# A change to a kernel

A Trainium2 kernel in Tile for eight cores. Each change is traced through the code before it is run; then its result is given, and at the end why.

## The reference

~~~python
import numpy as np
import jax
import jax.numpy as jnp
def _softmax(x, axis=-1):
    return jax.nn.softmax(x, axis=axis)
def _gelu(x):
    return jax.nn.gelu(x, approximate=True)
def _silu(x):
    return jax.nn.silu(x)
def _sigmoid(x):
    return jax.nn.sigmoid(x)
def _layernorm(x, axis=-1, eps=1e-05):
    m = jnp.mean(x, axis=axis, keepdims=True)
    v = jnp.var(x, axis=axis, keepdims=True)
    return (x - m) / jnp.sqrt(v + eps)
def _scatter_add(tgt, idx, src, axis=0):
    return tgt.at[idx].add(src)
def _segment_sum(src, seg, n):
    return jax.ops.segment_sum(src, seg, n)
kernel_name = 'mk_recurrent_d1_jaxref_r8_1de646'
def setup_float32(seed: int=0):
    np.random.seed(seed)
    _w = jnp.asarray
    def _L0_attn_setup():
        import jax, jax.numpy as jnp
        import numpy as np
        import math
        B, S, D, H = (4, 256, 128, 16)
        DK = D // H
        key = jax.random.key(0)
        ks = jax.random.split(key, 5)
        scale = 1.0 / math.sqrt(D)
        return {'x': jax.random.normal(ks[0], (B, S, D), dtype=jnp.float32), 'Wv': jax.random.normal(ks[1], (D, D), dtype=jnp.float32) * scale, 'bv': jax.random.normal(ks[2], (D,), dtype=jnp.float32) * scale, 'Wo': jax.random.normal(ks[3], (D, D), dtype=jnp.float32) * scale, 'bo': jax.random.normal(ks[4], (D,), dtype=jnp.float32) * scale}
    _L0_attn_in = _L0_attn_setup()
    def _L0_ffn_setup():
        import jax, jax.numpy as jnp
        import numpy as np
        E = 8
        TOP_K = 2
        LN_EPS = 1e-05
        def _layernorm(x, g, b):
            mu = jnp.mean(x, axis=-1, keepdims=True)
            var = jnp.var(x, axis=-1, keepdims=True)
            return (x - mu) * jax.lax.rsqrt(var + LN_EPS) * g + b
        key = jax.random.key(0)
        ks = jax.random.split(key, 4)
        B, T, H, HF = (4, 256, 128, 256)
        s_in = 1.0 / np.sqrt(H)
        s_hid = 1.0 / np.sqrt(HF)
        return {'x': jax.random.normal(ks[0], (B, T, H), dtype=jnp.float32), 'ln_g': jnp.ones((H,), dtype=jnp.float32), 'ln_b': jnp.zeros((H,), dtype=jnp.float32), 'rW': jax.random.normal(ks[1], (H, E), dtype=jnp.float32) * s_in, 'rb': jnp.zeros((E,), dtype=jnp.float32), 'W1': jax.random.normal(ks[2], (E, H, HF), dtype=jnp.float32) * s_in, 'b1': jnp.zeros((E, HF), dtype=jnp.float32), 'W2': jax.random.normal(ks[3], (E, HF, H), dtype=jnp.float32) * s_hid, 'b2': jnp.zeros((E, H), dtype=jnp.float32)}
    _L0_ffn_in = _L0_ffn_setup()
    _d = {'L0_attn_x': _L0_attn_in['x'], 'L0_attn_Wv': _L0_attn_in['Wv'], 'L0_attn_bv': _L0_attn_in['bv'], 'L0_attn_Wo': _L0_attn_in['Wo'], 'L0_attn_bo': _L0_attn_in['bo'], 'L0_ffn_ln_g': _L0_ffn_in['ln_g'], 'L0_ffn_ln_b': _L0_ffn_in['ln_b'], 'L0_ffn_rW': _L0_ffn_in['rW'], 'L0_ffn_rb': _L0_ffn_in['rb'], 'L0_ffn_W1': _L0_ffn_in['W1'], 'L0_ffn_b1': _L0_ffn_in['b1'], 'L0_ffn_W2': _L0_ffn_in['W2'], 'L0_ffn_b2': _L0_ffn_in['b2']}
    _x0 = _d['L0_attn_x']
    _d['L0_attn_x'] = jax.random.normal(jax.random.fold_in(jax.random.key(0), 1), (4, 1024, 128), dtype=_x0.dtype)
    del _x0
    return _d
def reference_float32(L0_attn_x, L0_attn_Wv, L0_attn_bv, L0_attn_Wo, L0_attn_bo, L0_ffn_ln_g, L0_ffn_ln_b, L0_ffn_rW, L0_ffn_rb, L0_ffn_W1, L0_ffn_b1, L0_ffn_W2, L0_ffn_b2):
    def _L0_attn_ref(x, Wv, bv, Wo, bo):
        import jax, jax.numpy as jnp
        import numpy as np
        import math
        B, S, D, H = (4, 256, 128, 16)
        DK = D // H
        b, s, d = x.shape
        h, dk = (H, DK)
        p = jnp.einsum('bsd,ed->bse', x, Wv) + bv
        p = p.reshape(b, s, h, dk).transpose(0, 2, 1, 3)
        q = k = v = p
        scores = jnp.einsum('bhqd,bhkd->bhqk', q, k) / math.sqrt(dk)
        attn = jax.nn.softmax(scores, axis=-1)
        out = jnp.einsum('bhqk,bhkd->bhqd', attn, v)
        out = out.reshape(b, s, h * dk)
        return jnp.einsum('bsd,ed->bse', out, Wo) + bo
    def _L0_ffn_ref(x, ln_g, ln_b, rW, rb, W1, b1, W2, b2):
        import jax, jax.numpy as jnp
        import numpy as np
        E = 8
        TOP_K = 2
        LN_EPS = 1e-05
        def _layernorm(x, g, b):
            mu = jnp.mean(x, axis=-1, keepdims=True)
            var = jnp.var(x, axis=-1, keepdims=True)
            return (x - mu) * jax.lax.rsqrt(var + LN_EPS) * g + b
        z = _layernorm(x, ln_g, ln_b)
        logits = jnp.einsum('bth,he->bte', z, rW) + rb
        probs = jax.nn.softmax(logits, axis=-1)
        topv, topi = jax.lax.top_k(probs, TOP_K)
        mask = jnp.sum(jax.nn.one_hot(topi, E, dtype=probs.dtype) * topv[..., None], axis=-2)
        denom = jnp.maximum(jnp.sum(mask, axis=-1, keepdims=True), 1e-08)
        w = mask / denom
        hid = jax.nn.gelu(jnp.einsum('bth,ehf->btef', z, W1) + b1, approximate=False)
        outs = jnp.einsum('btef,efh->bteh', hid, W2) + b2
        mixed = jnp.sum(outs * w[..., None], axis=2)
        return x + mixed
    x = L0_attn_x
    xn = _layernorm(x, axis=-1)
    s = _L0_attn_ref(xn, L0_attn_Wv, L0_attn_bv, L0_attn_Wo, L0_attn_bo)
    g = _silu(_L0_ffn_ref(xn, L0_ffn_ln_g, L0_ffn_ln_b, L0_ffn_rW, L0_ffn_rb, L0_ffn_W1, L0_ffn_b1, L0_ffn_W2, L0_ffn_b2))
    x = x + s * g
    return x
_drawn_inputs = setup_float32
def setup_float32(seed=0):
    import zlib
    import numpy as np
    out = dict(_drawn_inputs(seed))
    spreads = {'L0_ffn_ln_g': (1.0, 0.2),
     'L0_ffn_ln_b': (0.0, 0.1),
     'L0_ffn_rb': (0.0, 0.1),
     'L0_ffn_b1': (0.0, 0.292),
     'L0_ffn_b2': (0.0, 0.1)}
    factors = {}
    for name, (base, spread) in spreads.items():
        noise = np.random.default_rng([zlib.crc32(name.encode()), seed]).standard_normal(out[name].shape)
        drawn = base * np.exp(spread * noise) if base else spread * noise
        out[name] = jnp.asarray(drawn.astype(out[name].dtype))
    for name, factor in factors.items():
        out[name] = (out[name] * factor).astype(out[name].dtype)
    return out
def setup_inputs():
    return {k: jnp.asarray(v).astype(jnp.bfloat16) for k, v in setup_float32(0).items()}
def reference(**inputs):
    out = reference_float32(**{k: v.astype(jnp.float32) for k, v in inputs.items()})
    return jax.tree.map(lambda v: v.astype(jnp.bfloat16), out)
~~~

## The kernel

This version passes the check below.

~~~python
import contextlib
import math
import concourse.bass as bass
from concourse import masks, mybir
from concourse.libnrt import (
    PhysicalAddress,
    get_dma_mask_from_physical,
    logical_to_physical_core_id,
)
from concourse.kernels.custom_comms.operand import DstId, remote_transfer
BF = mybir.dt.bfloat16
F32 = mybir.dt.float32
U32 = mybir.dt.uint32
AF = mybir.ActivationFunctionType
ALU = mybir.AluOpType
AX = mybir.AxisListType
ENG = mybir.EngineType
NODE = 128
EPS = 1e-5
SCALE = 1.0 / math.sqrt(8.0)
SHIFT = 40.0
SAFE = 110.0
_LO = [[(0, 0, 4)], [(1, 1, 3), (3, 3, 1)]]
_HI = [[(0, 4, 4)], [(1, 4, 4)], [(2, 4, 4)], [(3, 4, 4)]]
_MID = [[(2, 2, 2), (6, 6, 2)]]
_END = [[(4, 4, 4)], [(5, 5, 3), (7, 7, 1)]]
ORDER = [_LO + _HI + _MID + _END, _LO[:1] + _HI + _LO[1:] + _END + _MID]
NSTEP = 9
SLOTS = [(1, 0), (2, 0), (3, 0), (4, 0), (5, 0), (6, 0), (7, 0), (5, 1), (6, 1), (7, 1)]
NROWS = [1, 4, 4, 4, 4, 4, 4, 1, 4, 4]
def input_shard_spec():
    return {
        "L0_attn_x": (("core_a", "core_b"), None, None),
        "L0_attn_Wv": ("hbm", None),
        "L0_attn_bv": ("hbm",),
    }
def _phys(logical, parity):
    return logical_to_physical_core_id(logical, parity, trn_type="TRN2")
def _same_map():
    return all(_phys(c, 0) == _phys(c, 1) for c in range(NODE))
def _mask(ps, pd, n, taken=0):
    free = get_dma_mask_from_physical(ps, pd) & ~taken
    mine = [e for e in range(16) if free >> e & 1][:n]
    assert len(mine) == n
    return sum(1 << e for e in mine)
def _send(arm, rank, src, dst, sem, n, taken=0):
    lg = arm.logical % NODE
    pd = _phys(lg - lg % 8 + rank, arm.node_id_4 & 1)
    mask = _mask(arm.pa.phys, pd, n, taken)
    pa = PhysicalAddress.from_phys(pd)
    return (
        remote_transfer(
            dst_ids=[DstId(rid=pa.rid, pnc=pa.pnc)],
            dma_engine_mask=mask,
            remote_sem=sem,
            src=src,
            dst=dst,
        ),
        mask,
    )
def kernel(tc, ins, outs):
    nc = tc.nc
    out = outs[0]
    arms_n = NODE if _same_map() else 4 * NODE
    x = ins["L0_attn_x"]
    W1, W2 = ins["L0_ffn_W1"], ins["L0_ffn_W2"]
    Wo = ins["L0_attn_Wo"]
    with (
        tc.sbuf_pool(name="sb", bufs=1) as sb,
        tc.sbuf_pool(name="eb", bufs=16) as eb,
        tc.sbuf_pool(name="hb", bufs=6) as hbp,
        tc.psum_pool(name="ps", bufs=3) as ps,
        tc.psum_pool(name="pa", bufs=1) as pacc,
        tc.manual_schedule(engines={ENG.PE, ENG.Activation, ENG.DVE, ENG.Pool, ENG.SP}),
    ):
        V, G, A, P = nc.vector, nc.gpsimd, nc.scalar, nc.tensor
        def S(dtype=F32):
            return ps.tile([128, 1024 if dtype == F32 else 2048], dtype, tag="S", name="S")
        def bankA(shape, dtype=F32):
            return pacc.tile(shape, dtype, tag="A", name="bA")
        def bankB(shape, dtype=F32):
            return pacc.tile(shape, dtype, tag="B", name="bB")
        x_sb = sb.tile([128, 8, 128], BF, name="x_sb")
        for g, eng in ((0, nc.sync), (1, A)):
            eng.dma_start(
                out=x_sb[:, 4 * g : 4 * g + 4, :],
                in_=x[0, 512 * g : 512 * g + 512, :].rearrange("(p t) d -> p t d", t=4),
            )
        wv_sb = sb.tile([64, 128], BF, name="wv_sb")
        nc.sync.dma_start(out=wv_sb[:], in_=ins["L0_attn_Wv"][:, :])
        epsb = sb.tile([128, 1], F32, name="epsb")
        rows = sb.tile([32, 128], BF, name="rows")
        V.memset(rows[:], 0.0)
        V.memset(epsb[:], EPS)
        warm = sb.tile([128, 1], F32, name="warm")
        bv = ins["L0_attn_bv"]
        for q in range(2):
            A.dma_start(
                out=rows[q : q + 1, :].rearrange("o (j c) -> o j c", j=4)[:, :, 0:8],
                in_=bv[32 * q : 32 * q + 32].rearrange("(o j k) -> o j k", o=1, j=4),
            )
        A.activation(warm[:], epsb[:], AF.Sqrt)
        nc.sync.dma_start(out=rows[2:18, :], in_=ins["L0_ffn_b1"][:, :].rearrange("e (u f) -> (e u) f", u=2))
        nc.sync.dma_start(out=rows[18:19, :], in_=ins["L0_ffn_ln_g"][:].rearrange("(o d) -> o d", o=1))
        nc.sync.dma_start(out=rows[19:20, :], in_=ins["L0_ffn_ln_b"][:].rearrange("(o d) -> o d", o=1))
        bvb = sb.tile([128, 64], BF, name="bvb")
        nc.sync.dma_start(out=bvb[:], in_=bv[:].partition_broadcast(128))
        wo_sb = sb.tile([128, 128], BF, name="wo_sb")
        rw_sb = sb.tile([128, 8], BF, name="rw_sb")
        rbb = sb.tile([128, 8], BF, name="rbb")
        bob = sb.tile([128, 128], BF, name="bob")
        b2_sb = sb.tile([8, 128], BF, name="b2_sb")
        w1_sb = sb.tile([128, 8, 256], BF, name="w1_sb")
        w2_sb = sb.tile([128, 8, 2, 128], BF, name="w2_sb")
        nc.sync.dma_start(out=rw_sb[:], in_=ins["L0_ffn_rW"][:, :])
        nc.sync.dma_start(out=rbb[:], in_=ins["L0_ffn_rb"][:].partition_broadcast(128))
        nc.sync.dma_start(out=wo_sb[:], in_=Wo[:, :])
        nc.sync.dma_start(out=bob[:], in_=ins["L0_attn_bo"][:].partition_broadcast(128))
        nc.sync.dma_start(out=b2_sb[:], in_=ins["L0_ffn_b2"][:, :])
        ident = sb.tile([128, 128], BF, name="ident")
        masks.make_identity(nc, ident[:])
        wvp = sb.tile([128, 2, 4, 32], BF, name="wvp")
        V.memset(wvp[:], 0.0)
        zero = sb.tile([128, 288], BF, name="zero")
        V.memset(zero[:], 0.0)
        eps2 = sb.tile([128, 1], F32, name="eps2")
        V.memset(eps2[:], EPS * EPS)
        wsel = sb.tile([128, 4, 224], BF, name="wsel")
        V.memset(wsel[:], 0.0)
        vaug = sb.tile([128, 8, 8, 9], BF, name="vaug")
        V.memset(vaug[:], 1.0)
        pid = G.partition_id()
        own0 = (pid % 2) * 4
        vbd_t = sb.tile([128, 28 * 4 * 72], BF, name="vbd")
        G.memset(vbd_t[:].bitcast(U32), 0)
        vbd = vbd_t[:].rearrange("p (a b j h k) -> p a b j h k", a=4, b=4, h=8, k=9)
        identf = sb.tile([128, 128], F32, name="identf")
        Ts, Tp = [], []
        for pr in range(4):
            T_t = sb.tile([128, 2 * 40 * 128], BF, name=f"T{pr}")
            Ts.append(T_t[:].rearrange("p (h s n e) -> p h s e n", h=2, n=128, e=2))
            Tp.append(T_t[:].bitcast(U32).rearrange("p (h s i c) -> p h s i c", h=2, i=4, c=32))
        def clear(pr):
            for s0 in (2, 16):
                G.memset(Tp[pr][:, :, s0 : s0 + 4, 2:4, :], 0)
        st = sb.tile([128, 8, 6], F32, name="st")
        mv = sb.tile([128, 8, 2], F32, name="mv")
        sd = sb.tile([128, 8, 2], F32, name="sd")
        mr = sb.tile([128, 8, 2], F32, name="mr")
        xn = sb.tile([128, 8, 128], BF, name="xn")
        xT = sb.tile([128, 1024], BF, name="xT")
        cols = sb.tile([128, 32], F32, name="cols")
        wvT = sb.tile([128, 64], BF, name="wvT")
        def bn(lo, hi):
            for i in range(lo, hi):
                V.bn_stats(st[:, i, :], x_sb[:, i, :])
        def aggr(lo, hi):
            for i in range(lo, hi):
                V.bn_aggr(mv[:, i, :], st[:, i, :])
            A.activation(sd[:, lo:hi, 0:1], mv[:, lo:hi, 1:2], AF.Sqrt, bias=epsb[:])
            A.activation(sd[:, lo:hi, 1:2], mv[:, lo:hi, 1:2], AF.Sqrt, scale=1.0 + EPS, bias=eps2[:])
        def norm(eng, i):
            eng.tensor_scalar(
                xn[:, i, :], x_sb[:, i, :], mv[:, i, 0:1], mr[:, i, 0:1], op0=ALU.subtract, op1=ALU.mult
            )
        pt = S(BF)
        pw = bankB([128, 96], BF)
        P.transpose(pw[:, 0:64], wv_sb[:], ident[0:64, 0:64])
        A.copy(wvp[:, :, :, 0:8], pw[:, 0:64].rearrange("p (q j k) -> p q j k", q=2, j=4))
        bn(0, 4)
        aggr(0, 4)
        A.copy(wvT[:], pw[:, 0:64])
        P.transpose(pw[:, 64:96], rows[:], ident[0:32, 0:32])
        A.copy(cols[:], pw[:, 64:96])
        bn(4, 8)
        V.reciprocal(mr[:, 0:4, 0:1], sd[:, 0:4, 0:1])
        aggr(4, 8)
        A.activation(warm[:], sd[:, 7, 0:1], AF.Exp, scale=0.0)
        for i, eng in enumerate((V, V, V, G)):
            norm(eng, i)
        for i in range(4):
            P.transpose(pt[:, 128 * i : 128 * i + 128], xn[:, i, :], ident[:])
        V.tensor_copy(xT[:, 0:512], pt[:, 0:512])
        V.reciprocal(mr[:, 4:8, 0:1], sd[:, 4:8, 0:1])
        V.reciprocal(mr[:, :, 1:2], sd[:, :, 1:2])
        norm(V, 4)
        norm(V, 5)
        pTa = sb.tile([128, 2048], BF, name="pTa")
        pT = [pTa[:, 0:1024], pTa[:, 1024:2048]]
        def proj(dst, q, c):
            P.matmul(
                dst,
                lhsT=wvp[:, q, :, :].rearrange("p j k -> p (j k)"),
                rhs=xT[:, 512 * c : 512 * c + 512],
                start=True,
                stop=True,
            )
        pp = bankA([128, 512])
        proj(pp[:], 0, 0)
        A.activation(pT[0][:, 0:512], pp[:], AF.Identity, bias=cols[:, 0:1])
        norm(V, 6)
        norm(V, 7)
        def second_half():
            ptB = bankB([128, 512], BF)
            for i in range(4):
                P.transpose(ptB[:, 128 * i : 128 * i + 128], xn[:, 4 + i, :], ident[:])
            V.tensor_copy(xT[:, 512:1024], ptB[:])
        def project_b(q, c, t):
            proj(t[:], q, c)
            V.tensor_scalar(
                pT[q][:, 512 * c : 512 * c + 512], t[:], cols[:, q : q + 1], None, op0=ALU.add
            )
        x_own = sb.tile([128, 4, 128], BF, name="x_own")
        mro = sb.tile([128, 4, 3], F32, name="mro")
        xno = sb.tile([128, 4, 128], F32, name="xno")
        zh = sb.tile([128, 4, 128], F32, name="zh")
        xnh = sb.tile([128, 4, 128], BF, name="xnh")
        zT = sb.tile([128, 512], F32, name="zT")
        zTb = sb.tile([128, 512], BF, name="zTb")
        zlo = sb.tile([128, 512], BF, name="zlo")
        wT = sb.tile([8, 512], BF, name="wT")
        wdr = nc.dram_tensor("wdr", [8, 512], BF)
        wb = sb.tile([128, 8, 512], BF, name="wb")
        woT = sb.tile([128, 128], BF, name="woT")
        fin = [sb.tile([128, 8, 256], BF, name=f"fin{c}") for c in range(2)]
        o_tok = sb.tile([128, 8, 8, 8], BF, name="o_tok")
        oT = sb.tile([128, 8, 2, 32], BF, name="oT")
        R = {}
        Es = {}
        def scores(n):
            q, s = divmod(n, NSTEP)
            tiles = [S(), S()]
            for j in range(4):
                o = 512 * (j % 2)
                for i, j0, w in ORDER[q][s]:
                    P.matmul(
                        tiles[j // 2][:, o : o + 128 * w],
                        lhsT=pT[q][32 * j : 32 * j + 8, 128 * i : 128 * i + 128],
                        rhs=pT[q][32 * j : 32 * j + 8, 128 * j0 : 128 * (j0 + w)],
                        start=True,
                        stop=True,
                        tile_position=(32 * j, 0),
                    )
                    o += 128 * w
            return tiles
        def exps(n, tiles):
            q, s = divmod(n, NSTEP)
            for pr in range(2):
                E = eb.tile([128, 1024], BF, tag="E", name="E")
                Es[n, pr] = E
                A.activation(E[:], tiles[pr][:], AF.Exp, scale=SCALE, bias=-SHIFT)
        def flips(n):
            q, s = divmod(n, NSTEP)
            for pr in range(2):
                E = Es[n, pr][:].bitcast(U32).rearrange("p (h n c) -> p h n c", h=2, c=32)
                o = 0
                for i, j0, w in ORDER[q][s]:
                    skip = 1 if j0 == i else 0
                    if w > skip:
                        slot = SLOTS.index((j0 + skip, i // 4))
                        V.transpose(
                            Tp[2 * q + pr][:, :, 2 * slot : 2 * (slot + w - skip), i % 4, :],
                            E[:, :, 2 * (o + skip) : 2 * (o + w), :],
                        )
                    o += w
        acc = {}
        def open_acc(q, which):
            t = (bankA if which == "A" else bankB)([128, 4, 8, 9])
            P.matmul(
                t[:].rearrange("p a b c -> p (a b c)"), lhsT=ident[:], rhs=zero[:],
                start=True, stop=False, skip_group_check=True,
            )
            acc[q, which] = t
        def av(n):
            q, s = divmod(n, NSTEP)
            accA = acc[q, "A"]
            for hq in range(4):
                E, o = Es[n, hq // 2], 0
                for i, j0, w in ORDER[q][s]:
                    for j in range(j0, j0 + w):
                        P.matmul(
                            accA[:, hq, j, :],
                            lhsT=E[:, 512 * (hq % 2) + o : 512 * (hq % 2) + o + 128],
                            rhs=vaug[:, i, 4 * q + hq, :],
                            start=False,
                            stop=False,
                            skip_group_check=True,
                        )
                        o += 128
        def low(q, slot, heads=range(4)):
            j, gi = SLOTS[slot]
            nr = NROWS[slot]
            accB = acc[q, "B"][:].rearrange("p h (g a) k -> p h g a k", g=2)
            for hq in heads:
                for b in range(4):
                    P.matmul(
                        accB[0 : 32 * nr, hq, gi, :, :],
                        lhsT=Ts[2 * q + hq // 2][:, hq % 2, 2 * slot + b // 2, b % 2, 0 : 32 * nr],
                        rhs=vbd[:, :, b, j - 1, 4 * q + hq, :],
                        start=False,
                        stop=False,
                        skip_group_check=True,
                    )
        asb = sb.tile([128, 4, 8, 9], F32, name="asb")
        bsb = sb.tile([128, 4, 2, 4, 9], BF, name="bsb")
        bpm = sb.tile([128, 4, 2, 4, 9], BF, name="bpm")
        def spill_a():
            V.tensor_copy(asb[:], acc[0, "A"][:])
        def spill_b(q):
            V.tensor_copy(bsb[:].rearrange("p a g h k -> p h g a k"), acc[q, "B"][:].rearrange("p h (g a) k -> p h g a k", g=2))
        bdr = nc.dram_tensor("bdr", [128, 288], BF)
        def permute():
            nc.sync.dma_start(out=bdr[:, :], in_=bsb[:].rearrange("p a g h k -> p (a g h k)"))
            for a in range(4):
                nc.sync.dma_start(
                    out=bpm[32 * a : 32 * a + 32, :, :, :, :].rearrange("c i g h k -> c i (g h k)"),
                    in_=bdr[:, :].rearrange("(i c) (a n) -> a c i n", i=4, a=4)[a],
                )
        def join():
            V.tensor_tensor(
                asb[:].rearrange("p h (g i) k -> p h g i k", g=2),
                asb[:].rearrange("p h (g i) k -> p h g i k", g=2),
                bpm[:].rearrange("p i g h k -> p h g i k"),
                op=ALU.add,
            )
        def merge(q):
            accA = acc[q, "A"]
            for gi in range(2):
                for i in range(4):
                    for a in range(4):
                        P.matmul(
                            accA[:, :, 4 * gi + i, :],
                            lhsT=wsel[:, i, 96 - 32 * a : 224 - 32 * a],
                            rhs=bsb[:, a, gi, :, :],
                            start=False,
                            stop=False,
                            skip_group_check=True,
                        )
        def normalise(q):
            src = asb if q == 0 else acc[1, "A"]
            rec = sb.tile([128, 4, 8, 1], F32, name=f"rec{q}")
            V.reciprocal(rec[:], src[:, :, :, 8:9])
            V.tensor_tensor(
                o_tok[:, 4 * q : 4 * q + 4, :, :],
                src[:, :, :, 0:8],
                rec[:].to_broadcast([128, 4, 8, 8]),
                op=ALU.mult,
            )
        def turn():
            po = R["po"] = bankA([64, 8, 128], BF)
            for h in range(8):
                P.transpose(po[:, h, :], o_tok[:, h, :, :].rearrange("p i k -> p (i k)"), ident[:])
        def turned(g):
            for m in range(4):
                V.tensor_copy(
                    oT[32 * m : 32 * m + 32, :, g, :],
                    R["po"][32 * g : 32 * g + 32, :, :].rearrange("k h (x m) -> k h m x", m=4)[:, :, m, :],
                )
        def b48(ap):
            return ap.to_broadcast([128, 4, 8])
        def own_norm():
            G.tensor_copy(mro[:, :, 0:1], mv[:, bass.ds(own0, 4), 0:1])
            G.tensor_copy(mro[:, :, 1:3], mr[:, bass.ds(own0, 4), :])
            G.tensor_copy(x_own[:], x_sb[:, bass.ds(own0, 4), :])
            for t in range(4):
                G.tensor_scalar(
                    zh[:, t, :], x_own[:, t, :], mro[:, t, 0:1], mro[:, t, 2:3], op0=ALU.subtract, op1=ALU.mult
                )
        def own_rest():
            for t in range(4):
                G.tensor_scalar(
                    xno[:, t, :], x_own[:, t, :], mro[:, t, 0:1], mro[:, t, 1:2], op0=ALU.subtract, op1=ALU.mult
                )
            G.tensor_copy(xnh[:], xno[:])
        def late_loads():
            nc.sync.dma_start(out=w1_sb[:], in_=W1[:, :, :].rearrange("e d f -> d e f"))
            nc.sync.dma_start(out=w2_sb[:], in_=W2[:, :, :].rearrange("e (u f) h -> f e u h", u=2))
        vdr = nc.dram_tensor("vdr", [128, 504], BF)
        def spread_v():
            nc.sync.dma_start(out=vdr[:, :], in_=vaug[:, 1:8, :, :].rearrange("p j h k -> p (j h k)"))
            for a in range(4):
                nc.sync.dma_start(
                    out=vbd_t[32 * a : 32 * a + 32, 2016 * a : 2016 * a + 2016].rearrange(
                        "m (u n) -> m u n", u=2
                    ),
                    in_=vdr[:, :].rearrange("(u m e) n -> m u (e n)", u=2, e=2),
                )
        def route_z():
            pz = bankB([128, 512])
            for t in range(4):
                P.transpose(pz[:, 128 * t : 128 * t + 128], zh[:, t, :], identf[:])
            V.tensor_scalar(zT[:], pz[:], cols[:, 18:19], cols[:, 19:20], op0=ALU.mult, op1=ALU.add)
            G.tensor_copy(zTb[:], zT[:])
            G.tensor_tensor(zlo[:], zT[:], zTb[:], op=ALU.subtract)
        def route_logits():
            pl = bankB([128, 4, 8])
            for t in range(4):
                c = slice(128 * t, 128 * t + 128)
                P.matmul(pl[:, t, :], lhsT=zTb[:, c], rhs=rw_sb[:], start=True, stop=False)
                P.matmul(pl[:, t, :], lhsT=zlo[:, c], rhs=rw_sb[:], start=False, stop=True)
            lg = R["lg"] = sb.tile([128, 4, 8], F32, name="lg")
            V.tensor_tensor(
                lg[:], pl[:], b48(rbb[:].rearrange("p (o e) -> p o e", o=1)), op=ALU.add
            )
            m = R["m"] = sb.tile([128, 4, 1], F32, name="m")
            V.tensor_reduce(m[:], lg[:], axis=AX.X, op=ALU.max)
            V.tensor_tensor(lg[:], lg[:], b48(m[:]), op=ALU.subtract)
        sq = xno[:].rearrange("p t (n k) -> p (t n) k", k=8)
        over = sb.tile([128, 1], BF, name="over")
        flag = sb.tile([1, 1], mybir.dt.int32, name="flag")
        def check_rows():
            vv = vaug[:, :, :, 0:8].rearrange("p i h k -> p (i h) k")
            G.tensor_tensor(sq, vv, vv, op=ALU.mult)
            for w in (4, 2, 1):
                G.tensor_tensor(sq[:, :, 0:w], sq[:, :, 0:w], sq[:, :, w : 2 * w], op=ALU.add)
        def check_max():
            top = sb.tile([128, 1], F32, name="top")
            V.tensor_reduce(top[:], sq[:, :, 0:1].rearrange("p n o -> p (n o)"), axis=AX.X, op=ALU.max)
            V.tensor_scalar(over[:], top[:], SAFE / SCALE, None, op0=ALU.is_gt)
        def check_flag():
            pf = bankA([1, 1])
            P.matmul(pf[:], lhsT=over[:], rhs=vaug[:, 0, 0, 8:9], start=True, stop=True)
            V.tensor_copy(flag[:], pf[:])
        def route_exp():
            ex = R["ex"] = sb.tile([128, 4, 8], F32, name="ex")
            A.activation(ex[:], R["lg"][:], AF.Exp)
        def route_prob():
            sm = sb.tile([128, 4, 1], F32, name="sm")
            V.tensor_reduce(sm[:], R["ex"][:], axis=AX.X, op=ALU.add)
            V.reciprocal(sm[:], sm[:])
            pr = R["pr"] = sb.tile([128, 4, 8], F32, name="pr")
            G.tensor_tensor(pr[:], R["ex"][:], b48(sm[:]), op=ALU.mult)
        tri = sb.tile([128, 8, 8], F32, name="tri")
        def route_tri():
            G.memset(tri[:], 1.0)
            G.affine_select(
                out=tri[:], in_=tri[:], pattern=[[1, 8], [-1, 8]], compare_op=ALU.is_gt, fill=0.0,
                base=0, channel_multiplier=0,
            )
        def route_cmp():
            pr = R["pr"]
            gt = R["gt"] = sb.tile([128, 4, 8, 8], F32, name="gt")
            eq = sb.tile([128, 4, 8, 8], F32, name="eq")
            mine = pr[:].rearrange("p t (e o) -> p t e o", o=1).to_broadcast([128, 4, 8, 8])
            other = pr[:].rearrange("p t (o e) -> p t o e", o=1).to_broadcast([128, 4, 8, 8])
            V.tensor_tensor(gt[:], other, mine, op=ALU.is_gt)
            V.tensor_tensor(eq[:], other, mine, op=ALU.is_equal)
            G.tensor_tensor(
                eq[:], eq[:],
                tri[:].rearrange("p (o e) f -> p o e f", o=1).to_broadcast([128, 4, 8, 8]), op=ALU.mult,
            )
            G.tensor_tensor(gt[:], gt[:], eq[:], op=ALU.add)
        def route_top():
            rank = sb.tile([128, 4, 8], F32, name="rank")
            V.tensor_reduce(rank[:], R["gt"][:], axis=AX.X, op=ALU.add)
            msk = R["msk"] = sb.tile([128, 4, 8], F32, name="msk")
            V.scalar_tensor_tensor(msk[:], rank[:], 1.5, R["pr"][:], op0=ALU.is_lt, op1=ALU.mult)
            dn = sb.tile([128, 4, 1], F32, name="dn")
            V.tensor_reduce(dn[:], msk[:], axis=AX.X, op=ALU.add)
            V.tensor_scalar(dn[:], dn[:], 1e-8, None, op0=ALU.max)
            V.reciprocal(dn[:], dn[:])
            wtok = R["wtok"] = sb.tile([128, 4, 8], BF, name="wtok")
            G.tensor_tensor(wtok[:], msk[:], b48(dn[:]), op=ALU.mult)
        def route_spread():
            pwt = bankA([128, 640], BF)
            for t in range(4):
                P.transpose(pwt[0:8, 128 * t : 128 * t + 128], R["wtok"][:, t, :], ident[:])
            P.transpose(pwt[:, 512:640], wo_sb[:], ident[:])
            V.tensor_copy(wT[:], pwt[0:8, 0:512])
            V.tensor_copy(woT[:], pwt[:, 512:640])
            nc.sync.dma_start(out=wdr[:, :], in_=wT[:])
            nc.sync.dma_start(
                out=wb[:].rearrange("p e n -> p (e n)"),
                in_=wdr[:, :].rearrange("e n -> (e n)").partition_broadcast(128),
            )
        def fallback():
            rv = nc.values_load(flag[0:1, 0:1], min_val=0, max_val=128)
            with tc.If(rv > 0):
                with tc.For_i(0, 16, 1) as n:
                    q4 = (n // 8) * 4
                    for j in range(4):
                        half = [bankA([128, 512]), bankB([128, 512])]
                        mx = hbp.tile([128, 2], F32, tag="mx", name="mx")
                        E = eb.tile([128, 2, 512], BF, tag="E", name="E")
                        row = slice(32 * j, 32 * j + 8)
                        qr = hbp.tile([8, 128], BF, tag="qr", name="qr", bufs=1)
                        ky = eb.tile([8, 1024], BF, tag="E", name="ky")
                        V.tensor_copy(qr[:], pTa[row, bass.ds(n * 128, 128)])
                        V.tensor_copy(ky[:], pTa[row, bass.ds((n // 8) * 1024, 1024)])
                        for c in range(2):
                            P.matmul(
                                half[c][:],
                                lhsT=qr[:],
                                rhs=ky[:, 512 * c : 512 * c + 512],
                                start=True,
                                stop=True,
                            )
                            V.tensor_reduce(mx[:, c : c + 1], half[c][:], axis=AX.X, op=ALU.max)
                        V.tensor_tensor(mx[:, 0:1], mx[:, 0:1], mx[:, 1:2], op=ALU.max)
                        V.tensor_scalar(mx[:, 0:1], mx[:, 0:1], -SCALE, None, op0=ALU.mult)
                        for c in range(2):
                            A.activation(E[:, c, :], half[c][:], AF.Exp, scale=SCALE, bias=mx[:, 0:1])
                        pe = bankA([128, 8, 128], BF)
                        for k in range(8):
                            P.transpose(pe[:, k, :], E[:, k // 4, 128 * (k % 4) : 128 * (k % 4) + 128], ident[:])
                        ET = eb.tile([128, 8, 128], BF, tag="E", name="ET")
                        V.tensor_copy(ET[:], pe[:])
                        oa = bankB([128, 9])
                        for k in range(8):
                            P.matmul(
                                oa[:],
                                lhsT=ET[:, k, :],
                                rhs=vaug[:, k, bass.ds(q4 + j, 1), :].rearrange("p o k -> p (o k)"),
                                start=(k == 0),
                                stop=(k == 7),
                            )
                        V.reciprocal(mx[:, 1:2], oa[:, 8:9])
                        V.tensor_scalar(
                            o_tok[:].rearrange("p h i k -> p (h i) k")[:, bass.ds((q4 + j) * 8 + n % 8, 1), :],
                            oa[:, 0:8].rearrange("p (o k) -> p o k", o=1),
                            mx[:, 1:2],
                            None,
                            op0=ALU.mult,
                        )
        with contextlib.ExitStack() as stack:
            lows = {0: [], 1: []}
            def run_lows(q, k):
                for _ in range(min(k, len(lows[q]))):
                    slot, hq = lows[q].pop(0)
                    low(q, slot, [hq])
            def add_lows(q, *slots):
                lows[q] += [(s, h) for s in slots for h in range(4)]
            def step(n, early=None, mid=None):
                t = scores(n)
                exps(n, t)
                if early:
                    early()
                flips(n)
            t = scores(0)
            exps(0, t)
            own_norm()
            second_half()
            G.tensor_copy(identf[:], ident[:])
            for pr in range(4):
                clear(pr)
            t = scores(1)
            exps(1, t)
            project_b(0, 1, bankA([128, 512]))
            pv = bankB([128, 8, 8, 8])
            for i in range(8):
                P.matmul(
                    pv[:, i, :, :], lhsT=xT[:, 128 * i : 128 * i + 128], rhs=wvT[:], start=True, stop=True
                )
            V.tensor_tensor(
                vaug[:, :, :, 0:8],
                pv[:],
                bvb[:].rearrange("p (o h k) -> p o h k", o=1, h=8).to_broadcast([128, 8, 8, 8]),
                op=ALU.add,
            )
            flips(0)
            spread_v()
            late_loads()
            t = scores(2)
            exps(2, t)
            project_b(1, 0, bankA([128, 512]))
            route_z()
            flips(1)
            t = scores(3)
            exps(3, t)
            project_b(1, 1, bankA([128, 512]))
            flips(2)
            check_rows()
            t = scores(4)
            exps(4, t)
            open_acc(0, "A")
            av(0)
            av(1)
            route_logits()
            flips(3)
            route_tri()
            G.tensor_copy(wsel[:, :, 96:128], ident[:].rearrange("p (i c) -> p i c", i=4))
            t = scores(5)
            exps(5, t)
            route_exp()
            av(2)
            av(3)
            open_acc(0, "B")
            flips(4)
            route_prob()
            t = scores(6)
            exps(6, t)
            flips(5)
            route_cmp()
            av(4)
            add_lows(0, 0, 1, 3, 4, 5, 6)
            run_lows(0, 7)
            t = scores(7)
            exps(7, t)
            flips(6)
            route_top()
            av(5)
            run_lows(0, 8)
            t = scores(8)
            exps(8, t)
            check_max()
            flips(7)
            add_lows(0, 2)
            av(6)
            run_lows(0, 8)
            own_rest()
            t = scores(9)
            exps(9, t)
            flips(8)
            av(7)
            add_lows(0, 7)
            run_lows(0, 8)
            t = scores(10)
            exps(10, t)
            av(8)
            spill_a()
            flips(9)
            check_flag()
            add_lows(0, 8, 9)
            run_lows(0, 40)
            t = scores(11)
            exps(11, t)
            spill_b(0)
            permute()
            route_spread()
            flips(10)
            open_acc(1, "B")
            add_lows(1, 0)
            run_lows(1, 4)
            for c in range(2):
                G.memset(fin[c][:].rearrange("p r n -> p (r n)").bitcast(U32), 0)
            cc = stack.enter_context(
                tc.collective(replica_groups=[list(range(8))], shared_outs=[fin[0][:], fin[1][:]], sems=2)
            )
            t = scores(12)
            exps(12, t)
            flips(11)
            open_acc(1, "A")
            av(9)
            av(10)
            t = scores(13)
            exps(13, t)
            flips(12)
            av(11)
            t = scores(14)
            exps(14, t)
            flips(13)
            av(12)
            add_lows(1, 3, 4, 5, 6)
            run_lows(1, 5)
            t = scores(15)
            exps(15, t)
            flips(14)
            av(13)
            run_lows(1, 7)
            t = scores(16)
            exps(16, t)
            flips(15)
            join()
            normalise(0)
            av(14)
            add_lows(1, 1, 7)
            run_lows(1, 7)
            t = scores(17)
            exps(17, t)
            flips(16)
            av(15)
            run_lows(1, 40)
            flips(17)
            def project():
                sp = bankA([128, 4, 128])
                oTf = oT[:].rearrange("k h g x -> k (h g x)").rearrange("k (p t) -> k t p", t=4)
                for t in range(4):
                    P.matmul(sp[:, t, :], lhsT=oTf[:, t, :], rhs=woT[:], start=True, stop=True)
                s_sb = sb.tile([128, 4, 128], BF, name="s_sb")
                V.tensor_tensor(
                    s_sb[:], sp[:],
                    bob[:].rearrange("p (o d) -> p o d", o=1).to_broadcast([128, 4, 128]), op=ALU.add,
                )
                return s_sb
            W1o, mixt = {}, {}
            def up(e):
                ph = W1o[e] = S()
                for u in range(2):
                    P.matmul(
                        ph[:, 512 * u : 512 * u + 512],
                        lhsT=w1_sb[:, e, 128 * u : 128 * u + 128],
                        rhs=zTb[:],
                        start=True,
                        stop=True,
                    )
            hws = {}
            def act(e):
                for u in range(2):
                    k = 2 * e + u
                    hid = hbp.tile([128, 512], BF, tag="hid", name="hid")
                    hw = hbp.tile([128, 512], BF, tag="hw", name="hw")
                    A.activation(
                        hid[:], W1o[e][:, 512 * u : 512 * u + 512], AF.Gelu, bias=cols[:, 2 + k : 3 + k]
                    )
                    eng = G if k in (5, 9) else V
                    eng.tensor_tensor(hw[:], hid[:], wb[:, e, :], op=ALU.mult)
                    hws[e, u] = hw
            def down(e):
                for u in range(2):
                    for t in range(4):
                        P.matmul(
                            mixt["m"][:, t, :],
                            lhsT=hws[e, u][:, 128 * t : 128 * t + 128],
                            rhs=w2_sb[:, e, u, :],
                            start=False,
                            stop=False,
                            skip_group_check=True,
                        )
            up(0)
            add_lows(1, 8)
            run_lows(1, 4)
            av(16)
            add_lows(1, 2, 9)
            run_lows(1, 40)
            spill_b(1)
            up(1)
            av(17)
            merge(1)
            normalise(1)
            up(2)
            fallback()
            act(0)
            mix = mixt["m"] = bankB([128, 4, 128])
            P.matmul(
                mix[:].rearrange("p t d -> p (t d)"), lhsT=ident[:],
                rhs=xnh[:].rearrange("p t d -> p (t d)"),
                start=True, stop=False, skip_group_check=True,
            )
            for t in range(4):
                P.matmul(
                    mix[:, t, :], lhsT=wT[:, 128 * t : 128 * t + 128], rhs=b2_sb[:],
                    start=False, stop=False, skip_group_check=True,
                )
            turn()
            up(3)
            act(1)
            turned(0)
            down(0)
            up(4)
            act(2)
            turned(1)
            down(1)
            up(5)
            act(3)
            s_sb = project()
            down(2)
            for e in range(4, 8):
                if e + 2 < 8:
                    up(e + 2)
                act(e)
                down(e - 1)
            down(7)
            gate = sb.tile([128, 4, 128], BF, name="gate")
            res = sb.tile([128, 4, 128], BF, name="res")
            hs = [slice(0, 2), slice(2, 4)]
            for h in hs:
                A.activation(gate[:, h, :], mix[:, h, :], AF.Silu)
                V.tensor_tensor(gate[:, h, :], gate[:, h, :], s_sb[:, h, :], op=ALU.mult)
                V.tensor_tensor(res[:, h, :], gate[:, h, :], x_own[:, h, :], op=ALU.add)
            def gathered(c):
                nc.sync.dma_start(
                    out=out[:, :, :].rearrange("b (h p t) d -> p (b h) t d", h=2, t=4)[
                        :, 1:8, 2 * c : 2 * c + 2, :
                    ],
                    in_=fin[c][:].rearrange("p r (t d) -> p r t d", t=2)[:, 1:8, :, :],
                )
            nc.scalar.dma_start(out=out[0, 0:512, :].rearrange("(p t) d -> p t d", t=4), in_=res[:])
            for phase in range(3):
                for arm in tc.SwitchCoreId([ENG.Pool], n=arms_n):
                    rank = arm.logical % 8
                    if phase < 2 and rank > 0:
                        src = res[:, hs[phase], :].rearrange("p t d -> p (t d)")
                        a, _ = _send(arm, 0, src, fin[phase][:, rank, :], cc.sems[phase].sem, 8)
                        cc.remote_dma_fused([a])
                    if phase == 0 and rank == 0:
                        cc.wait_entry_barrier(synchronizes=[fin[0][:], fin[1][:]])
                    if phase > 0 and rank == 0:
                        cc.wait_inc(cc.sems[phase - 1], 56, acquire=[fin[phase - 1][:]])
                if phase > 0:
                    gathered(phase - 1)
~~~

## The check

Each version is built for the chip and then run in the instruction-level simulator with its race detector on. The run must end, and the outputs must be finite and agree with the reference within bounds. A version can fail by a data race, a semaphore race, a deadlock, NaN or inf, wrong values, a read of memory that it has not written, or a refusal by the build. The simulator fills memory that was never written with NaN and refuses most reads of bytes that still belong to an earlier tile. Tile gives a tile its slot at its first write; tiles of one tag take their slots in the order in which the code first writes them, while other ready work may be reordered; a deadlock over slots is found when the kernel is built.

## Change 1, to the kernel above

~~~diff
--- before.py
+++ after.py
@@ -24,7 +24,7 @@
 _HI = [[(0, 4, 4)], [(1, 4, 4)], [(2, 4, 4)], [(3, 4, 4)]]
 _MID = [[(2, 2, 2), (6, 6, 2)]]
 _END = [[(4, 4, 4)], [(5, 5, 3), (7, 7, 1)]]
-ORDER = [_LO + _HI + _MID + _END, _LO[:1] + _HI + _LO[1:] + _END + _MID]
+ORDER = [_LO + _MID + _HI + _END, _HI + _END + _MID + _LO]
 NSTEP = 9
 SLOTS = [(1, 0), (2, 0), (3, 0), (4, 0), (5, 0), (6, 0), (7, 0), (5, 1), (6, 1), (7, 1)]
 NROWS = [1, 4, 4, 4, 4, 4, 4, 1, 4, 4]
@@ -121,12 +121,10 @@
         masks.make_identity(nc, ident[:])
         wvp = sb.tile([128, 2, 4, 32], BF, name="wvp")
         V.memset(wvp[:], 0.0)
-        zero = sb.tile([128, 288], BF, name="zero")
+        zero = sb.tile([128, 512], BF, name="zero")
         V.memset(zero[:], 0.0)
         eps2 = sb.tile([128, 1], F32, name="eps2")
         V.memset(eps2[:], EPS * EPS)
-        wsel = sb.tile([128, 4, 224], BF, name="wsel")
-        V.memset(wsel[:], 0.0)
         vaug = sb.tile([128, 8, 8, 9], BF, name="vaug")
         V.memset(vaug[:], 1.0)
         pid = G.partition_id()
@@ -264,29 +262,32 @@
                         )
                     o += w
         acc = {}
-        def open_acc(q, which):
-            t = (bankA if which == "A" else bankB)([128, 4, 8, 9])
+        def open_a(q, half):
+            acc[q, half] = bankA([128, 512])
+            P.matmul(acc[q, half][:], lhsT=ident[:], rhs=zero[:], start=True, stop=False, skip_group_check=True)
+        def open_b(q):
+            t = acc[q, "B"] = bankB([128, 4, 8, 9])
             P.matmul(
-                t[:].rearrange("p a b c -> p (a b c)"), lhsT=ident[:], rhs=zero[:],
+                t[:].rearrange("p a b c -> p (a b c)"), lhsT=ident[:], rhs=zero[:, 0:288],
                 start=True, stop=False, skip_group_check=True,
             )
-            acc[q, which] = t
-        def av(n):
+        def av(n, half):
             q, s = divmod(n, NSTEP)
-            accA = acc[q, "A"]
-            for hq in range(4):
-                E, o = Es[n, hq // 2], 0
-                for i, j0, w in ORDER[q][s]:
-                    for j in range(j0, j0 + w):
+            o = 0
+            for i, j0, w in ORDER[q][s]:
+                if j0 // 4 == half:
+                    c = 128 * (j0 % 4)
+                    for hq in range(4):
                         P.matmul(
-                            accA[:, hq, j, :],
-                            lhsT=E[:, 512 * (hq % 2) + o : 512 * (hq % 2) + o + 128],
-                            rhs=vaug[:, i, 4 * q + hq, :],
+                            acc[q, half][32 * hq : 32 * hq + 9, c : c + 128 * w],
+                            lhsT=vaug[:, i, 4 * q + hq, :],
+                            rhs=Es[n, hq // 2][:, 512 * (hq % 2) + o : 512 * (hq % 2) + o + 128 * w],
                             start=False,
                             stop=False,
+                            tile_position=(0, 32 * hq),
                             skip_group_check=True,
                         )
-                        o += 128
+                o += 128 * w
         def low(q, slot, heads=range(4)):
             j, gi = SLOTS[slot]
             nr = NROWS[slot]
@@ -301,43 +302,42 @@
                         stop=False,
                         skip_group_check=True,
                     )
-        asb = sb.tile([128, 4, 8, 9], F32, name="asb")
+        aT = [sb.tile([128, 512], BF, name=f"aT{c}") for c in range(2)]
         bsb = sb.tile([128, 4, 2, 4, 9], BF, name="bsb")
-        bpm = sb.tile([128, 4, 2, 4, 9], BF, name="bpm")
-        def spill_a():
-            V.tensor_copy(asb[:], acc[0, "A"][:])
+        def spill_a(q, half):
+            V.tensor_copy(aT[half][:], acc[q, half][:])
         def spill_b(q):
             V.tensor_copy(bsb[:].rearrange("p a g h k -> p h g a k"), acc[q, "B"][:].rearrange("p h (g a) k -> p h g a k", g=2))
-        bdr = nc.dram_tensor("bdr", [128, 288], BF)
-        def permute():
-            nc.sync.dma_start(out=bdr[:, :], in_=bsb[:].rearrange("p a g h k -> p (a g h k)"))
-            for a in range(4):
-                nc.sync.dma_start(
-                    out=bpm[32 * a : 32 * a + 32, :, :, :, :].rearrange("c i g h k -> c i (g h k)"),
-                    in_=bdr[:, :].rearrange("(i c) (a n) -> a c i n", i=4, a=4)[a],
-                )
-        def join():
-            V.tensor_tensor(
-                asb[:].rearrange("p h (g i) k -> p h g i k", g=2),
-                asb[:].rearrange("p h (g i) k -> p h g i k", g=2),
-                bpm[:].rearrange("p i g h k -> p h g i k"),
-                op=ALU.add,
-            )
         def merge(q):
-            accA = acc[q, "A"]
+            accC = acc[q, "C"] = bankA([128, 4, 8, 9])
+            P.matmul(
+                accC[:].rearrange("p a b c -> p (a b c)"), lhsT=ident[:], rhs=zero[:, 0:288],
+                start=True, stop=False, skip_group_check=True,
+            )
+            for i in range(8):
+                P.matmul(
+                    accC[:, :, i, :],
+                    lhsT=aT[i // 4][:, 128 * (i % 4) : 128 * (i % 4) + 128],
+                    rhs=ident[:].rearrange("p (h k) -> p h k", h=4)[:, :, 0:9],
+                    start=False,
+                    stop=False,
+                    skip_group_check=True,
+                )
+            accg = accC[:].rearrange("p h (g i) k -> p g i h k", g=2)
             for gi in range(2):
                 for i in range(4):
                     for a in range(4):
                         P.matmul(
-                            accA[:, :, 4 * gi + i, :],
-                            lhsT=wsel[:, i, 96 - 32 * a : 224 - 32 * a],
+                            accg[32 * a : 32 * a + 32, gi, i, :, :],
+                            lhsT=ident[:, 32 * i : 32 * i + 32],
                             rhs=bsb[:, a, gi, :, :],
                             start=False,
                             stop=False,
+                            tile_position=(0, 32 * a),
                             skip_group_check=True,
                         )
         def normalise(q):
-            src = asb if q == 0 else acc[1, "A"]
+            src = acc[q, "C"]
             rec = sb.tile([128, 4, 8, 1], F32, name=f"rec{q}")
             V.reciprocal(rec[:], src[:, :, :, 8:9])
             V.tensor_tensor(
@@ -572,65 +572,63 @@
             check_rows()
             t = scores(4)
             exps(4, t)
-            open_acc(0, "A")
-            av(0)
-            av(1)
+            open_a(0, 0)
+            av(0, 0)
+            av(1, 0)
+            av(2, 0)
             route_logits()
             flips(3)
+            spill_a(0, 0)
             route_tri()
-            G.tensor_copy(wsel[:, :, 96:128], ident[:].rearrange("p (i c) -> p i c", i=4))
             t = scores(5)
             exps(5, t)
             route_exp()
-            av(2)
-            av(3)
-            open_acc(0, "B")
+            open_b(0)
+            open_a(0, 1)
+            av(2, 1)
+            av(3, 1)
             flips(4)
             route_prob()
             t = scores(6)
             exps(6, t)
             flips(5)
             route_cmp()
-            av(4)
-            add_lows(0, 0, 1, 3, 4, 5, 6)
-            run_lows(0, 7)
+            av(4, 1)
+            add_lows(0, 0, 1, 2)
+            run_lows(0, 8)
             t = scores(7)
             exps(7, t)
             flips(6)
             route_top()
-            av(5)
+            av(5, 1)
+            add_lows(0, 3, 4, 5, 6)
             run_lows(0, 8)
             t = scores(8)
             exps(8, t)
             check_max()
             flips(7)
-            add_lows(0, 2)
-            av(6)
+            av(6, 1)
             run_lows(0, 8)
             own_rest()
             t = scores(9)
             exps(9, t)
             flips(8)
-            av(7)
+            av(7, 1)
             add_lows(0, 7)
             run_lows(0, 8)
             t = scores(10)
             exps(10, t)
-            av(8)
-            spill_a()
+            av(8, 1)
+            spill_a(0, 1)
             flips(9)
-            check_flag()
             add_lows(0, 8, 9)
             run_lows(0, 40)
             t = scores(11)
             exps(11, t)
             spill_b(0)
-            permute()
+            flips(10)
+            check_flag()
             route_spread()
-            flips(10)
-            open_acc(1, "B")
-            add_lows(1, 0)
-            run_lows(1, 4)
             for c in range(2):
                 G.memset(fin[c][:].rearrange("p r n -> p (r n)").bitcast(U32), 0)
             cc = stack.enter_context(
@@ -638,39 +636,41 @@
             )
             t = scores(12)
             exps(12, t)
+            merge(0)
+            normalise(0)
             flips(11)
-            open_acc(1, "A")
-            av(9)
-            av(10)
+            open_b(1)
             t = scores(13)
             exps(13, t)
             flips(12)
-            av(11)
+            open_a(1, 1)
+            av(9, 1)
+            av(10, 1)
+            av(11, 1)
+            add_lows(1, 3, 4, 5, 6)
+            run_lows(1, 4)
             t = scores(14)
             exps(14, t)
             flips(13)
-            av(12)
-            add_lows(1, 3, 4, 5, 6)
-            run_lows(1, 5)
+            av(12, 1)
+            run_lows(1, 8)
             t = scores(15)
             exps(15, t)
             flips(14)
-            av(13)
-            run_lows(1, 7)
+            av(13, 1)
+            add_lows(1, 7)
+            run_lows(1, 8)
             t = scores(16)
             exps(16, t)
             flips(15)
-            join()
-            normalise(0)
-            av(14)
-            add_lows(1, 1, 7)
-            run_lows(1, 7)
+            av(14, 1)
+            add_lows(1, 8)
+            run_lows(1, 4)
             t = scores(17)
             exps(17, t)
+            av(15, 1)
+            spill_a(1, 1)
             flips(16)
-            av(15)
-            run_lows(1, 40)
-            flips(17)
             def project():
                 sp = bankA([128, 4, 128])
                 oTf = oT[:].rearrange("k h g x -> k (h g x)").rearrange("k (p t) -> k t p", t=4)
@@ -717,17 +717,23 @@
                             skip_group_check=True,
                         )
             up(0)
-            add_lows(1, 8)
-            run_lows(1, 4)
-            av(16)
-            add_lows(1, 2, 9)
+            add_lows(1, 9)
+            run_lows(1, 40)
+            open_a(1, 0)
+            av(15, 0)
+            av(16, 0)
+            up(1)
+            add_lows(1, 0)
+            run_lows(1, 40)
+            av(17, 0)
+            flips(17)
+            spill_a(1, 0)
+            up(2)
+            add_lows(1, 1, 2)
             run_lows(1, 40)
             spill_b(1)
-            up(1)
-            av(17)
             merge(1)
             normalise(1)
-            up(2)
             fallback()
             act(0)
             mix = mixt["m"] = bankB([128, 4, 128])
~~~

### Trace

1. Hunks in order.
 - `ORDER`: new step order for both head groups q=0 and q=1.
 - `zero` widens from 288 to 512; `wsel` is removed.
 - `open_acc` becomes `open_a` (tag A, [128,512]) and `open_b` (tag B).
 - `av(n, half)` now has `vaug` stationary, E moving, and column tiles.
 - `asb`, `bpm`, `permute` and `join` go; two bf16 `aT` tiles arrive.
 - `merge` opens `acc[q,"C"]` in tag A, adds `aT` through `ident`, then `bsb` through column tiles. `normalise` reads C for both q.
 - The schedule of steps 4 to 17 and the tail is rewritten; `check_flag` moves after `flips(10)`.

2. ORDER. For q=0, n=0 is (0,0,4), n=1 is (1,1,3),(3,3,1), n=2 is (2,2,2),(6,6,2), n=3..6 are HI, n=7 is (4,4,4), n=8 is (5,5,3),(7,7,1). For q=1, n=9..12 are HI, 13 and 14 END, 15 MID, 16 and 17 LO. Each step sums to width 4, so 512 columns.
 Does n=2 read `pT[0]` columns 768:1024 too early? `project_b(0, 1, ...)` precedes `scores(2)`, and `second_half()` precedes that. For q=1, both `project_b(1, ...)` calls precede `scores(4)`, well before `scores(9)`. Both reads have their writer.

3. Flip slots. n=0 writes slots 0..2 at i%4=0. n=1 writes slots 1..2 at 1. n=2 writes slot 2 at 2, and (6,6,2) with skip gives (7,1), slot 9, at 2. HI writes slots 3..6. (4,4,4) writes 7..9, and (5,5,3) writes 8..9. `clear` zeroes slots 1, 2, 8, 9 at i%4 = 2 and 3. It is written before `flips(0)`, so the earlier flip of slots 2 and 9 still follows the zeroing; the overlap is a tile dependency that Tile orders.

4. Does any `low` read a slot not yet flipped? For q=0: after `flips(5)`, slots 0,1,2 are queued (they need n=0,1,2) and 8 calls run slots 0,1. After `flips(6)`, 3..6 are added and 8 calls run slots 2,3. Then come 4,5; after `flips(8)`, 6 and 7 (n=7 is flipped). Slots 8,9 follow `flips(9)` and need n=7,8 and n=2. Total 40 calls.
 For q=1: 3..6 are queued after `flips(12)`, 4 calls; 8 more after `flips(13)` do slots 4,5; 8 after `flips(14)` do 6 and 7; slot 8 follows `flips(15)`. Slot 9 needs 13,14,15. Slot 0 follows `flips(16)`, and 1,2 follow `flips(17)`. All ten are covered before `spill_b(1)`.

5. `av` coverage. Half 0 of q=0 takes n=0,1,2; half 1 takes 2..8. For q=1, half 1 takes 9..15 and half 0 takes 15,16,17. n=15 is used in both halves, (6,6,2) then (2,2,2), and `o += 128 * w` advances even for the skipped piece, so (6,6,2) reads offset 256. Columns: (1,1,3) gives c=128, end 512; (5,5,3) the same; (7,7,1) gives 384 to 512. No piece crosses a half.

6. Is the new `av` matmul legal and equal? lhsT `vaug[:, i, 4q+hq, :]` is K=128, M=9; rhs is bf16 E, N at most 512; output starts at partition 32hq, with `tile_position=(0, 32 * hq)`. The Trainium skill on TensorE says the column position must match the output's start partition at 0/32/64/96, and it does. The result is out[k, token] = sum of v[key,k]·E[key,token], the transpose of the old product. Output fits one 2 KiB bank.

7. Accumulation bits. `open_a` writes 128 x 512 zeros with start=True, setting bits over the bank. Every later matmul has start=False, so it adds. Could the four column tiles collide in one bank? The Trainium skill on PSUM gives different column tiles the same bank on disjoint partitions; the forbidden case is different row tiles, and here all rows start at 0. The row tiles of `scores` write S banks, one per j. No bank conflict follows.

8. `spill_a` copies all 128 partitions. Partitions 9..31 of each quadrant hold the zeros of `open_a`, so `aT` has no unwritten bytes. In `merge`, rhs is `ident` as (h k), columns 0:9, [128,4,9]: out[token,h,k] = aT[32h+k, token]. The last trip i=7 uses `aT[1]` columns 384:512. This agrees with `accC[:, :, i, :]`.

9. The second part of `merge`. Old window `wsel[:, i, 96-32a : 224-32a]` put `ident[:, 32i:32i+32]` at output columns 32a..32a+31. The new form writes partitions 32a..32a+31 directly, with lhsT of M=32 at column tile 32a. At a=3, i=3: output partition 96+c takes bsb row 96+c, as before. `accg[..., gi, i, :, :]` is the same block 4gi+i. For q=0 this replaces `bpm[32a+c, i]` = row (i c), group a: the same map. The bank was opened over 288 columns on all partitions, so bits are set.

10. Tags A and B, one slot each. A: `pp` and the `project_b` tiles, half 0 (ends at `spill_a(0,0)`), half 1 (ends at `spill_a(0,1)`), `pf`, `pwt`, C of q=0 (ends at `normalise(0)`), q=1 half 1, half 0, C, fallback, then `po` and `sp`. B: `pw`, `ptB`, `pv`, `pz`, `pl`, q=0 B (ends at `spill_b(0)`), q=1 B (ends at `spill_b(1)`), fallback, `mix`. Does any older tile get touched after its successor's first write? `open_a(0, 1)` follows `spill_a(0, 0)`; `open_b(0)` follows the read of `pl`; `check_flag` now follows `spill_a(0, 1)`; `open_b(1)` follows `spill_b(0)`. No wait cycle.

11. Tag E has 16 slots, eight steps. `exps(17)` needs n=9 released, and `av(9, 1)` and `flips(9)` lie earlier in the code. `exps(10)` needs n=2, whose last use `av(2, 1)` is at step 5. For S, `up(0)`, `up(1)`, `up(2)` take three slots; they wait only for exps 16 and 17, whose ACT work does not wait for those matmuls. No deadlock appears.

12. `aT[1]` is rewritten by `spill_a(1, 1)` after `merge(0)` has read it; `bsb` likewise between `spill_b(0)` and `spill_b(1)`. Tile orders these WAR pairs. No use of `wsel`, `asb`, `bpm` or `open_acc` remains. The DMA waits removed with `permute` guarded only `bpm`.

13. `normalise` takes one PSUM input plus SBUF `rec` in its multiply, within the one-PSUM-input rule for VectorE. SBUF shrinks: +448 +2048 −1792 −1152 −576 bytes.

14. Precision. Partial sums and denominators in `aT` are now rounded to bf16, about 0.2 to 0.4 % relative. E, `bsb`, `o_tok` and the output are already bf16; exponents near e^-40 are in bf16 range. The bound is not printed, so a small risk stays.

15. Weighing. No certain fault was met. The riskiest new access is the M=9 column-tiled accumulation, closed by `tile_position=(0, 32 * hq)` matching the output start and by the full-bank opening with `zero[:]`. The remaining doubts are the builder's tile handling at M=9 and the bf16 spill. The forecast is a pass.

Verdict before the run: it passes the check (chance of passing: 83 in 100).

### Result

The version passed the check.

## Why change 1 passed

A near version gave wrong values:

~~~text
AssertionError: relative error 4.070856e-01 > 2e-2
assert 0.4070856076263472 < 0.02
~~~

From that version to this one:

~~~diff
--- before.py
+++ after.py
@@ -311,4 +311,8 @@
         def merge(q):
             accC = acc[q, "C"] = bankA([128, 4, 8, 9])
+            P.matmul(
+                accC[:].rearrange("p a b c -> p (a b c)"), lhsT=ident[:], rhs=zero[:, 0:288],
+                start=True, stop=False, skip_group_check=True,
+            )
             for i in range(8):
                 P.matmul(
@@ -316,5 +320,5 @@
                     lhsT=aT[i // 4][:, 128 * (i % 4) : 128 * (i % 4) + 128],
                     rhs=ident[:].rearrange("p (h k) -> p h k", h=4)[:, :, 0:9],
-                    start=True,
+                    start=False,
                     stop=False,
                     skip_group_check=True,
~~~

The place most easily broken is `merge`. Eight matmuls put `aT` into bank C, each covering all 128 partitions but only the columns of one block `i`. Column-tiled matmuls with `start=False` then add `bsb` to the same columns.

The Trainium skill's PSUM page gives the rule: a first matmul clears the written-bits of its whole 2 KiB bank on every quadrant it writes, and a later one without that flag overwrites where the bit is clear.

In the near version each of the eight has `start=True`. After `i=7` only block 7's 36 columns keep their bits. For blocks 0 to 6 the `bsb` matmul therefore replaces the `aT` part instead of adding. Data and denominators stay finite but lose those terms, which fits `relative error 4.070856e-01 > 2e-2`.

The passing version opens the bank once with `rhs=zero[:, 0:288]` and `start=True`, over all 288 columns and all partitions. All later matmuls carry `start=False`, so both parts add. Both `merge(0)` and `merge(1)` make this opening. The simulator follows the bits; neither version was run on a chip.

The trace in hindsight. The forecast was right. Step 9 decided it: "The bank was opened over 288 columns on all partitions, so bits are set." Step 15 called the `av` accumulation riskiest, while the near run failed in `merge`.

Step 12 is false: "guarded only `bpm`". The removed `permute` also stored `bsb` into `bdr` and reloaded it, so its waits covered the read of `bsb` and the contents of `bdr` too. Nothing is lost: `bdr` has no remaining reader, and `merge` now reads `bsb` itself before `spill_b(1)`.

The run settles the doubts of steps 14 and 15 for this check: the bf16 spill stays within the 2e-2 bound, and the nine-row column tiles build and run.

To carry over. When a change splits one PSUM accumulation into pieces that cover different columns of the same bank, check that a `start=True` comes before or on the first piece on every quadrant used (or that the region was set to 0 first and no matmul there carries it), and that none is issued after a piece to which a later matmul still adds.
